# A change to a kernel

A Trainium2 kernel in raw Bass. Each change is traced through the code before it is run; then its result is given, and at the end why.

## The inputs

The reference program's inputs, by name, type and shape:

~~~text
x: float32 [50000, 128]
src: int32 [25000]
dst: int32 [25000]
edge_attr_64: float32 [25000, 64]
L0_gnn_W: float32 [128, 320]
L0_gnn_b: float32 [128]
L1_gnn_kernel: float32 [128, 128]
L1_gnn_kernel_attention: float32 [256, 1]
L2_gnn_W1l: float32 [128, 128]
L2_gnn_b1: float32 [128]
L2_gnn_W1r: float32 [128, 128]
L2_gnn_W2l: float32 [128, 128]
L2_gnn_b2: float32 [128]
L2_gnn_W2r: float32 [128, 128]
L3_gnn_qw: float32 [4, 128, 32]
L3_gnn_kw: float32 [4, 128, 32]
L3_gnn_ln_gamma: float32 [128]
L3_gnn_ln_beta: float32 [128]
L3_gnn_out_w: float32 [128, 128]
L3_gnn_out_b: float32 [128]
~~~

## The kernel

This version passes the check below. Parts that the changes do not touch are left out, as marked.

~~~python
import concourse.bass as bass
from concourse import mybir
from contextlib import ExitStack
P = 128
F = 128
FE = 64
N_NODES = 50000
N_EDGES = 25000
T = 196
FULL_P = N_EDGES // T
LAST_T = N_EDGES - FULL_P * T
SLOTS = P * T
J = 4
STEPS = T // J
DJ = 8
DENSE_FULL = N_NODES // (P * DJ)
# ... lines 17 to 22 stand in the diff
EPS = 1e-5
FAR = 1 << 20
PAD_NODE = 65535
LOW = 1e30
STEEP = 32.0
TIE = 11.0 / 128
# ... lines 29 to 35 stand in the diff
    def first_use(self):
        return isinstance(self.k, int) and self.k == 0
    def index(self):
        return 2 * self.k + self.b
class Back(Step):
    def index(self):
        return (2 * self.k + self.b) * -1 + (STEPS - 1)
def back(g):
    return Back(g.k, g.b)
def step(s):
    return Step(s // 2, s % 2, s % 4, s // 4)
class Signal:
    def __init__(self, sem, base, per):
        self.sem, self.base, self.per = sem, base, per
    def at(self, steps):
        return self.base + self.per * steps
class Ring:
    def __init__(self, sems, base, n, steps, dense=False):
        self.sems, self.base, self.n, self.dense = sems, base, n, dense
        self.end = [base[0] + 16 * n * ((steps + 1) // 2), base[1] + 16 * n * (steps // 2)]
        if dense:
            self.end[DENSE_FULL % 2] += 16 * n * (len(TAIL_PARTS) - 1)
def is_tail(g):
    return isinstance(g.k, int) and g.index() == DENSE_FULL
def parts(g):
    return TAIL_PARTS if is_tail(g) else ((0, P),)
class Quad:
    def __init__(self, sems, base, n, steps):
        self.sems, self.base, self.n = sems, base, n
        self.end = [base[q] + 16 * n * ((steps - q + 3) // 4) for q in range(4)]
def wait_quad(eng, quad, g):
    eng.wait_ge(quad.sems[g.q], 16 * quad.n * g.of4 + (quad.base[g.q] + 16 * quad.n))
def wait_done(eng, signal, g):
    eng.wait_ge(signal.sem, signal.per * g.index() + (signal.base + signal.per))
def wait_part(eng, signal, g, part):
    eng.wait_ge(signal.sem, signal.per * g.index() + (signal.base + part))
def wait_free(eng, signal, g):
    if not g.first_use():
        eng.wait_ge(signal.sem, signal.per * g.index() + (signal.base - signal.per))
    elif signal.base:
        eng.wait_ge(signal.sem, signal.base)
def wait_previous(eng, signal, g):
    if not (isinstance(g.k, int) and g.index() == 0 and signal.base == 0):
        eng.wait_ge(signal.sem, signal.per * g.index() + signal.base)
def wait_landed(eng, ring, g):
    if ring.dense and is_tail(g):
        eng.wait_ge(ring.sems[g.b], ring.end[g.b])
    else:
        eng.wait_ge(ring.sems[g.b], 16 * ring.n * g.k + (ring.base[g.b] + 16 * ring.n))
def wait_drained(eng, ring, g):
    if not g.first_use() or ring.base[g.b]:
        eng.wait_ge(ring.sems[g.b], 16 * ring.n * g.k + ring.base[g.b])
def wait_all(eng, ring):
    for b in range(2):
        eng.wait_ge(ring.sems[b], ring.end[b])
# ... lines 91 to 113 stand in the diff
        for lag, stage in stages:
            if 0 <= s - lag < STEPS:
                stage(step(s - lag))
def edges(*stages):
# ... lines 118 to 123 stand in the diff
    return (lag, stage, DENSE_STEPS)
def gnn_program(nc, x, src, dst, edge_attr, w0, b0, w_gat, att, w1l, b1, w1r, w2l, b2, w2r,
                qw, kw, gamma, beta, out_w, out_b, out):
    fp32 = mybir.dt.float32
    bf16 = mybir.dt.bfloat16
# ... lines 129 to 133 left out
    with ctx:
        def sb(name, shape, dt=fp32):
            return ctx.enter_context(nc.sbuf_tensor(name, shape, dt))
        def sem(name):
            return ctx.enter_context(nc.semaphore(name))
# ... lines 139 to 144 left out
        x1_table, x2_table, h1_table, x3_table = (table(f"{n}_table", SLOTS + N_NODES) for n in ("x1", "x2", "h1", "x3"))
        y_nodes = table("y_nodes", N_NODES)
# ... lines 147 to 158 left out
        def dense_p(g):
            return TAIL_P if is_tail(g) else P
        def node_rows(tab, base, g):
            pn = dense_p(g)
            rows = tab[bass.ds(g.index() * (P * DJ) + base, pn * DJ), :]
            return rows.rearrange("(p j) f -> p j f", p=pn)
# ... lines 165 to 230 left out
        node_in, node_sums, node_out, node_h1, node_y = (dense_ring(f"node_{n}", w) for n, w in (
# ... lines 232 to 240 left out
        gate = ring("gate")
# ... lines 242 to 244 left out
        same = [t[:, :, :, :].rearrange("p b j f -> p (b j f)").rearrange("p (j i) -> p j i", j=J) for t in (node_h1, node_y)]
# ... lines 246 to 249 left out
        earlier = sb("earlier", [P, (J - 1) * P + P])
        sums = ring("sums", ACC_W)
        key4 = sb("key4", [P, 2, 5, J])
        add_idx = sb("add_idx", [P, 2, J], i32)
        junk = sb("junk", [P, 2, J, F])
# ... lines 255 to 261 stand in the diff
        newton = sb("newton", [P, 2, 3, J + DJ])
        hit4 = sb("hit4", [P, 2, 2 * J])
        gaps = node_sums[:, :, :, :].rearrange("p b j f -> p (b j f)")[:, 0:2 * J * (T + 1)].rearrange("p (b j c) -> p b j c", b=2, j=J)
        src_row = node_h1[:, 0, :, :].rearrange("p j f -> p (j f)").rearrange("p (b e) -> p b e", b=2)
        past = same_bf[:, :, 0, :]
# ... lines 267 to 278 left out
        ea_tail = junk[0:LAST_T, 0, 0, 0:FE]
        fix_ready, dummies_zero = sem("fix_ready"), sem("dummies_zero")
        PER = {"accd": J, "spread": J, "dpe": 2, "dact": 2, "newton": 11}
        def norm(k, inverted=True):
            return [f"{k}_{n}" for n in ("bn", "ve", "rt", "nm")] + [f"{k}_rc"] * inverted
        LAYERS = {
            "nodes1": dict(front=["n_bn", "n_ve", "n_nm", "n_row"], rings=dict(n_in=1, n_out=1, n_zero=1), steps=DENSE_STEPS),
            "msg": dict(front=["probe", "dpe", "dact", "found", "tr_a", "cp_a", "tr_b", "cp_b", "tr_e", "cp_e", "mm", "sig", "msgd"],
                        back=["accd", "pre", "newd", "e_bn", "e_ve", "e_cn", "e_nm", "newton"],
                        rings=dict(gathered=J, eain=3, srow_in=1, dumped=1, stored=1), quads=dict(quad=J)),
            "gat": dict(front=["score", "e0", "e1", "e2", "expd", "msgd", "keyd", "bcd", "tr_a", "samed", "rep0", "rep1",
                               "rep2", "rep3", "mm", "cp_a", "mm2", "cp_b", "w_hi", "w_r1", "w_mid", "w_r2", "w_lo", "same_bf",
                               "spread"],
                        rings=dict(gathered=J, own=1), parts=dict(added=16 * J)),
            "x2": dict(front=["rcs", "rc0", "rc1", "pre", "newd"] + norm("e"), rings=dict(gathered=J, own=1, stored=1)),
            "nodes2": dict(front=["n_rcs", "n_rc0", "n_rc1", "n_pre", "x2tp", "x2tc", "h1p", "h1tc", "h1tp", "h1c", "yp", "y", "n_row"] + norm("n"),
# ... lines 295 to 301 stand in the diff
                         rings=dict(own=1, stored=1), quads=dict(quad=J)),
            "nodes4": dict(front=norm("n") + ["n_pre", "n_row"], rings=dict(n_in=1, n_out=1), steps=DENSE_STEPS),
            "att2": dict(front=["msgd"],
                         back=["accd", "rcp", "rcp2", "pre", "msg0", "tr_a", "cp_a", "mm", "pre2", "newd"]
                         + norm("n") + norm("a"),
                         rings=dict(qin=1, own=1, dumped=1, scattered=WJ), steps=WIDE_STEPS, per=dict(accd=WJ)),
        }
        sems, counts, flow = {}, {}, {}
        for layer, use in LAYERS.items():
            flow[layer] = {}
            steps = use.get("steps", STEPS)
            for kind, total in (("front", steps), ("back", steps + 1)):
                for n in use.get(kind, []):
                    if n not in sems:
                        sems[n], counts[n] = sem(n), 0
                    per = use.get("per", PER).get(n, 1)
                    flow[layer][n] = Signal(sems[n], counts[n], per)
                    counts[n] += per * total
# ... lines 320 to 326 stand in the diff
                    sems[n], counts[n] = sem4(n), [0, 0, 0, 0]
                flow[layer][n] = Quad(sems[n], counts[n], m, steps)
# ... lines 329 to 334 stand in the diff
        FIX, LAST_B = Step(STEPS // 2, STEPS % 2), (STEPS - 1) % 2
        WIDE_FIX, WIDE_LAST_B = Step(WIDE_STEPS // 2, WIDE_STEPS % 2), (WIDE_STEPS - 1) % 2
        own4 = [rows[:, b, :, :] for rows in (own_rows, own2_rows) for b in range(2)]
        src4 = [rows[:, b, :, :] for rows in (src_rows, sums) for b in range(2)]
        block = ctx.enter_context(nc.Block())
        def fours(ap, g):
            return ap[:, bass.ds(g.index() * J, J)]
# ... lines 342 to 346 left out
        def sevens(ap, g):
            return ap[:, bass.ds(g.index() * WJ, WJ)]
        def wide_rows(tab, width, g):
            v = tab[0:SLOTS, :].rearrange("(p t) f -> p t f", p=P)
            return v[:, bass.ds(g.index() * WJ, WJ), 0:width]
# ... lines 352 to 354 left out
        def _(sp):
# ... lines 356 to 360 left out
            for lo, hi in pieces:
                sp.dma_start(src_i[lo:hi, :], src_p[lo:hi]).then_inc(src_in, 16)
            sp.dma_start(src_i[FULL_P:P, 0:LAST_T], last_src).then_inc(src_in, 16)
            for lo, hi in pieces:
                sp.dma_start(dst_i[lo:hi, 1:T + 1], by_p[lo:hi]).then_inc(dst_in, 16)
            sp.dma_start(dst_i[FULL_P:P, 1:LAST_T + 1], last_dst).then_inc(dst_in, 16)
            for lo, hi in pieces:
                sp.dma_start(prev_i[lo + 1:hi + 1, :], by_p[lo:hi]).then_inc(dst_in, 16)
            with nc.allow_non_contiguous_dma(reason="one value a partition"):
                for lo, hi in ((0, 112), (112, FULL_P - 1)):
                    sp.dma_start(dst_i[lo:hi, T + 1:T + 2], by_p[lo + 1:hi + 1, 0:1]).then_inc(next_in, 16)
                sp.dma_start(dst_i[FULL_P - 1:FULL_P, T + 1:T + 2], last_dst[:, 0:1]).then_inc(next_in, 16)
# ... lines 373 to 388 left out
            sp.dma_start(ea_last[0:LAST_T, :], ea_tail).then_inc(tail_out, 16)
            sp.wait_ge(consts_made, 3)
            sp.dma_start(ea_last[LAST_T:T, :], zeros[0:T - LAST_T, 0:FE]).then_inc(tail_out, 16)
# ... lines 392 to 395 left out
            def dump_and_store(L, tab):
                def dump(g):
                    wait_done(sp, L["accd"], g)
                    sp.dma_start(acc_rows(g), acc[:, g.b, :, :]).then_inc(L["dumped"].sems[g.b], 16)
                def store(g):
                    wait_done(sp, L["newd"], g)
                    sp.dma_start(slot_rows(tab, g), new_rows[:, g.b, :, :]).then_inc(L["stored"].sems[g.b], 16)
                return dump, store
            def load_nodes(D, tab, base, used):
                def load(g):
                    wait_free(sp, D[used], g)
                    for lo, hi in parts(g):
                        sp.dma_start(node_in[lo:hi, g.b, :, :], node_rows(tab, base, g)[lo:hi]).then_inc(D["n_in"].sems[g.b], 16)
                return load
            def store_nodes(D, tab, base):
                def store(g):
                    wait_done(sp, D["n_row"], g)
                    for lo, hi in parts(g):
                        sp.dma_start(node_rows(tab, base, g)[lo:hi], node_out[lo:hi, g.b, :, :]).then_inc(D["n_out"].sems[g.b], 16)
                return store
            D = flow["nodes1"]
            def zero_sums(g):
                wait_drained(sp, D["n_zero"], g)
                sp.dma_start(sums_rows(g), zeros[:, :]).then_inc(D["n_zero"].sems[g.b], 16)
# ... lines 420 to 423 left out
            def load_src_row(g):
                wait_free(sp, L["probe"], g)
                settle(sp)
                sp.dma_start(src_row[:, g.b, :], src_line[bass.ds(g.index() * (J * P), J * P)].partition_broadcast(P))\
                    .then_inc(L["srow_in"].sems[g.b], 16)
            ea_v = edge_attr[0:cut, :].rearrange("(p t) f -> p (t f)", p=FULL_P)
            ea_end = ea_last.rearrange("(p t) f -> p (t f)", p=1)
            def load_ea(g):
                wait_free(sp, L["tr_e"], g)
                at = bass.ds(g.index() * (J * FE), J * FE)
                for lo, hi in ((0, 112), (112, FULL_P)):
                    sp.dma_start(ea_rows[lo:hi, g.b, :, :], ea_v[lo:hi, at]).then_inc(L["eain"].sems[g.b], 16)
                sp.dma_start(ea_rows[FULL_P:P, g.b, :, :], ea_end[:, at]).then_inc(L["eain"].sems[g.b], 16)
            dump, store = dump_and_store(L, x1_table)
            pipeline(sp, DENSE_FULL, edges((0, load_src_row), (0, load_ea)) + [nodes(0, load_nodes(D, x, 0, "n_row"))] + edges((2, dump), (3, store))
                     + [nodes(1, zero_sums), nodes(2, store_nodes(D, x1_table, SLOTS))])
            def load_own(L, signal, tab, to, ring):
                def load(g):
                    wait_free(sp, signal, g)
                    sp.dma_start(to[:, g.b, :, :], slot_rows(tab, g)).then_inc(ring.sems[g.b], 16)
# ... lines 444 to 447 left out
            def load_own_back(L, tab, to):
                def load(g):
                    wait_free(sp, L["spread"], g)
                    sp.dma_start(to[:, g.b, :, :], slot_rows(tab, back(g))).then_inc(L["own"].sems[g.b], 16)
                return load
            pipeline(sp, STEPS, edges((0, load_own_back(L, x1_table, own2_rows))))
            L, D = flow["x2"], flow["nodes2"]
            wait_all(sp, flow["nodes1"]["n_out"])
            sp.wait_ge(flow["gat"]["added"].sem, flow["gat"]["added"].at(STEPS))
            load_x1 = load_nodes(D, x1_table, SLOTS, "n_row")
            def load_x1_sums(g):
                wait_free(sp, D["n_pre"], g)
                for lo, hi in parts(g):
                    sp.dma_start(node_sums[lo:hi, g.b, :, :], node_rows(gat_sums, 0, g)[lo:hi]).then_inc(D["n_in"].sems[g.b], 16)
                load_x1(g)
            def store_h1(g):
                wait_done(sp, D["h1c"], g)
# ... lines 465 to 484 stand in the diff
            dump, store = dump_and_store(L, x3_table)
            h1_own = load_own(L, L["tr_b"], h1_table, own_rows, L["own"])
            x2_own = load_own(L, L["pre"], x2_table, own2_rows, L["own2"])
            def both(g):
                h1_own(g)
                x2_own(g)
# ... lines 491 to 496 stand in the diff
                wait_done(sp, L["newd"], g)
                sp.dma_start(slot_rows(q_rows, back(g)), new_rows[:, g.b, :, :]).then_inc(L["stored"].sems[g.b], 16)
            pipeline(sp, DENSE_FULL, edges((0, load_own_back(L, x3_table, own_rows))) + [nodes(0, load_nodes(D, x3_table, SLOTS, "n_row"))]
                     + edges((2, store_q)) + [nodes(2, store_nodes(D, out, 0))])
            L = flow["att2"]
            wait_all(sp, flow["att1"]["stored"])
            def load_q(g):
                wait_free(sp, L["msgd"], g)
                sp.dma_start(node_in[:, g.b, 0:WJ, :], wide_rows(q_rows, F, g)).then_inc(L["qin"].sems[g.b], 16)
            def dump_wide(g):
                wait_done(sp, L["accd"], g)
                sp.dma_start(wide_rows(acc_dump, ACC_W, g), wide_acc[g.b][:, 0:WJ, :]).then_inc(L["dumped"].sems[g.b], 16)
            def load_x3(g):
                wait_free(sp, L["pre2"], g)
                sp.dma_start(wide_own[g.b][:, 0:WJ, :], wide_rows(x3_table, F, g)).then_inc(L["own"].sems[g.b], 16)
            pipeline(sp, WIDE_STEPS, wide_edges((0, load_q), (1, dump_wide), (1, load_x3)))
# ... lines 513 to 515 left out
        def _(pool):
# ... lines 517 to 548 left out
            def gather(L, g, indices, tab, to, width=F):
                settle(pool)
                for j in range(J):
                    g_.indirect_dma_start(
                        out=to[:, g.b, j, 0:width], out_offset=None, in_=tab,
                        in_offset=bass.IndirectOffsetOnAxis(ap=indices(j), axis=0)).then_inc(L["gathered"].sems[g.b], 16)
            def gather4(L, g, indices, tab, to4, used):
                if g.index() >= 4:
                    pool.wait_ge(L[used].sem, L[used].at(g.index() - 3))
                for j in range(J):
                    g_.indirect_dma_start(
                        out=to4[g.q][:, j, 0:F], out_offset=None, in_=tab,
                        in_offset=bass.IndirectOffsetOnAxis(ap=indices(j), axis=0)).then_inc(L["quad"].sems[g.q], 16)
# ... lines 562 to 572 left out
            def fix_scatter(L, tab, idx, rows, n, out_ring="stored", made=new_rows[:, FIX.b, 0, :], steps=STEPS):
                wait_all(pool, L[out_ring])
                pool.wait_ge(L["newd"].sem, L["newd"].at(steps + 1))
# ... lines 576 to 591 left out
            wait_all(pool, flow["nodes1"]["n_out"])
# ... lines 593 to 598 left out
            def add_sums(g):
                wait_done(pool, G["cp_b"], g)
                wait_done(pool, G["rep2"], g)
                if not (isinstance(g.k, int) and g.index() == 0):
                    pool.wait_ge(G["added"].sem, G["added"].per * g.index())
# ... lines 604 to 621 left out
            wait_all(pool, flow["nodes2"]["n_out"])
            unrolled(pool, (0, gather_sources(L, x2_table[:, :])))
            n = fix_gather(L, fix_read, x2_table[:, :])
            fix_scatter(L, h1_table[:, :], fix_write, SLOTS, n)
            L = flow["sage2"]
            wait_all(pool, flow["nodes2"]["n_h1"])
            unrolled(pool, (0, gather_sources(L, h1_table[:, :])))
            n = fix_gather(L, fix_read, h1_table[:, :], x2_table[:, :])
# ... lines 630 to 635 stand in the diff
            L = flow["att2"]
            wait_all(pool, flow["nodes4"]["n_out"])
            def scatter_rows(g):
                wait_done(pool, L["newd"], g)
                settle(pool)
                for j in range(WJ):
                    t = g.index() * WJ + j
                    g_.indirect_dma_start(
                        out=out[:, :], out_offset=bass.IndirectOffsetOnAxis(ap=out_index[:, t:t + 1], axis=0),
                        in_=wide_new[:, g.b, j, :], in_offset=None,
                        bounds_check=N_NODES - 1, oob_is_err=False).then_inc(L["scattered"].sems[g.b], 16)
            for s in range(WIDE_STEPS):
                scatter_rows(step(s))
            n = fix_gather(L, fix_read, x3_table[:, :])
            fix_scatter(L, out[:, :], fix_out, N_NODES, n, "scattered", wide_new[:, WIDE_FIX.b, 0, :], WIDE_STEPS)
        @block.tensor
        def _(pe):
# ... lines 653 to 686 left out
            def carry(L, width, used, steps=STEPS, last=acc[:, LAST_B, J - 1, :]):
                pe.wait_ge(L["accd"].sem, L["accd"].at(steps))
                pe.wait_ge(used.sem, used.at(steps))
# ... lines 690 to 714 left out
            def probe(h):
                def make(g):
                    wait_done(pe, L["probe"], g)
                    wait_part(pe, L["dact"], g, h)
                    for i in range(2):
                        out_c, t = slice(i * (T + 1), (i + 1) * (T + 1)), 2 * h + i
                        lhs = past[:, g.b, t * P:(t + 1) * P]
                        te.matmul(ps[2][1][:, out_c], lhs, rise_hi[:, :], start=True, stop=False)
                        last = te.matmul(ps[2][1][:, out_c], lhs, rise_lo[:, :], start=False, stop=True)
                    last.then_inc(L["dpe"].sem, 1)
# ... lines 725 to 776 left out
            def nodes_y(g):
# ... lines 778 to 891 left out
        def _(act):
            sc = nc.scalar
            act.wait_ge(cols_in, 16 * 5)
            sc.activation(sbeta_col, beta_col, ACT.Silu).then_inc(act_prep, 1)
            def roots(L, k):
                def root(g, jn=None):
                    pn, jn = dense_p(g) if k == "n" else P, jn or (J if k == "e" else DJ)
                    wait_done(act, L[f"{k}_ve"], g)
                    at = NORM[k][1][0:pn, g.b, 0:jn]
                    sc.activation(at, at, ACT.Sqrt).then_inc(L[f"{k}_rt"].sem, 1)
                return root
            def normed_rows(L, k, rows, to, made, out_ring=None, used=(), root_of=None):
                def make(g, jn=None):
                    pn, jn = dense_p(g) if k == "n" else P, jn or (J if k == "e" else DJ)
                    root = root_of(g) if root_of else NORM[k][1][:, g.b, :]
                    if out_ring:
                        wait_drained(act, L[out_ring], g)
                    for signal in used:
                        wait_free(act, L[signal], g)
                    wait_done(act, L[f"{k}_nm"], g)
                    for j in range(jn):
                        last = sc.activation(to[0:pn, g.b, j, :], rows[0:pn, g.b, j, 0:F], ACT.Identity,
                                             bias=NORM[k][2][0:pn, g.b, j:j + 1], scale=root[0:pn, j:j + 1])
                    last.then_inc(L[made].sem, 1)
                return make
            def copy_out(L, g, bank, to, produced, copied, free, jn=J):
                wait_done(act, L[produced], g)
                wait_free(act, L[free], g)
                sc.activation(to[:, g.b, 0:jn * F], ps[bank][g.b][:, 0:jn * F], ACT.Copy).then_inc(L[copied].sem, 1)
            L = flow["msg"]
            def copy_ends(g):
# ... lines 923 to 925 left out
                sc.activation(t_e[0:FE, g.b, :], ps[2][0][0:FE, :], ACT.Copy).then_inc(L["cp_e"].sem, 1)
# ... lines 927 to 931 left out
            def count_past(h):
                def make(g):
                    if h == 0:
                        wait_free(act, L["found"], g)
                    wait_part(act, L["dpe"], g, h + 1)
                    for i in range(2):
                        j, at = 2 * h + i, i * (T + 1)
                        sc.activation(gaps[:, g.b, j, 0:T], ps[2][1][:, at:at + T], ACT.Tanh, bias=one_of(srcb, g, j), scale=-STEEP,
                                      accum_out=hit4[:, g.b, j:j + 1])
                    sc.activation(hit4[:, g.b, J + 2 * h:J + 2 * h + 2], ps[2][1][:, T:2 * T + 2:T + 1], ACT.Copy).then_inc(L["dact"].sem, 1)
# ... lines 942 to 949 left out
            def exp_scores(g):
# ... lines 951 to 953 left out
                sc.activation(edge4[:, g.b, 4, :], edge4[:, g.b, 3, :], ACT.Exp).then_inc(L["expd"].sem, 1)
# ... lines 955 to 967 left out
            def gat_copy_sums(g):
                wait_done(act, L["mm"], g)
                wait_free(act, L["mm2"], g)
                sc.activation(t_c[:, g.b, :], ps[2][g.b][:, :], ACT.Copy).then_inc(L["cp_a"].sem, 1)
            def gat_copy_projected(g):
                if not g.first_use():
                    act.wait_ge(L["added"].sem, L["added"].per * (g.index() - 1))
# ... lines 975 to 988 left out
            def nodes_copy_x2t(g):
                wait_done(act, D["x2tp"], g)
                wait_free(act, D["h1p"], g)
                for h, c in banks:
                    last = sc.activation(node_x2t[:, g.b, c], ps[0][h][:, :], ACT.Copy)
                last.then_inc(D["x2tc"].sem, 1)
            def nodes_relu(g):
                wait_done(act, D["h1p"], g)
                wait_free(act, D["h1tp"], g)
                for h, c in banks:
                    last = sc.activation(node_h1t[:, g.b, c], ps[1][h][:, :], ACT.Relu, bias=b1_col)
                last.then_inc(D["h1tc"].sem, 1)
            def nodes_copy_h1(g):
                pn = dense_p(g)
                wait_done(act, D["h1tp"], g)
                wait_drained(act, D["n_h1"], g)
                for h, _ in banks:
# ... lines 1006 to 1016 stand in the diff
                copy_out(L, g, 1, t_b, "tr_b", "cp_b", "mm", jn)
            def sage_relu(g, jn=J):
                wait_done(act, L["mm"], g)
                wait_free(act, L["mm2"], g)
                sc.activation(t_c[:, g.b, 0:jn * F], ps[2][g.b][:, 0:jn * F], ACT.Relu, bias=b1_col).then_inc(L["cp_c"].sem, 1)
            def h1_rows(g, jn=J):
                wait_done(act, L["mm2"], g)
                wait_drained(act, L["stored"], g)
# ... lines 1025 to 1033 stand in the diff
            L = flow["sage2"]
            new_x3, root = normed_rows(L, "e", pre, new_rows, "newd", "stored"), roots(L, "e")
            pipeline(act, STEPS, edges((3, new_x3), (2, root), (0, sage_copies)))
            sage_copies(FIX, 1)
            root(FIX, 1)
# ... lines 1039 to 1043 left out
            def queries_keys_out(g):
# ... lines 1045 to 1047 left out
                if g.first_use():
                    act.wait_ge(opened, 4)
                sc.activation(new_rows[:, g.b, :, :].rearrange("p j f -> p (j f)"), ps[2][g.b][:, :], ACT.Copy)\
                    .then_inc(L["newd"].sem, 1)
                wait_done(act, L["mm2"], g)
                sc.activation(gate[:, g.b, :, :].rearrange("p j f -> p (j f)"), ps[3][g.b][:, :], ACT.Copy,
                              scale=float(HID) ** -0.5).then_inc(L["cp_c"].sem, 1)
# ... lines 1055 to 1061 left out
            wait_all(act, flow["nodes4"]["n_out"])
            def silu(g, jn=WJ):
                wait_done(act, L["tr_a"], g)
                wait_free(act, L["mm"], g)
                for lo in range(0, jn, J):
                    n = min(J, jn - lo) * F
                    last = sc.activation(wide_t[g.b][:, lo * F:lo * F + n], ps[g.b][lo // J][:, 0:n], ACT.Silu,
                                         bias=beta_col, scale=gamma_col)
# ... lines 1070 to 1084 left out
        def _(dve):
# ... lines 1086 to 1091 left out
            first, last_ = d[:, 1:2], d[:, T:T + 1]
# ... lines 1093 to 1143 left out
            def stats(L, k, g, rows, pn, n):
                wait_free(dve, L[f"{k}_nm"], g)
                for j in range(0, n, 2):
                    last = v.bn_stats(NORM[k][0][0:pn, g.b, j:j + 2, :].rearrange("p j c -> p (j c)"),
                                      rows[0:pn, g.b, j:j + 2, 0:F].rearrange("p j f -> p f j"))
                last.then_inc(L[f"{k}_bn"].sem, 1)
            def variances(L, k, g, pn, n, root):
                wait_done(dve, L[f"{k}_bn"], g)
                v.tensor_scalar(root[0:pn, 0:n], NORM[k][0][0:pn, g.b, 0:n, 2], 1.0 / F, EPS, ALU.mult, ALU.add).then_inc(L[f"{k}_ve"].sem, 1)
# ... lines 1153 to 1157 left out
            def shift_of(L, k, g, pn, n, root):
                v.scalar_tensor_tensor(NORM[k][2][0:pn, g.b, 0:n], NORM[k][0][0:pn, g.b, 0:n, 1], -1.0, root, ALU.mult, ALU.mult)\
                    .then_inc(L[f"{k}_nm"].sem, 1)
# ... lines 1161 to 1163 left out
            def shifts(L, k, only_canon=False):
                def make(g, jn=None):
                    pn, jn = dense_p(g) if k == "n" else P, jn or (J if k == "e" else DJ)
                    at = NORM[k][1][0:pn, g.b, 0:jn]
                    wait_done(dve, L[f"{k}_rt"], g)
                    v.reciprocal(at, at).then_inc(L[f"{k}_rc"].sem, 1)
                    wait_done(dve, L[f"{k}_rc"], g)
                    if only_canon:
                        canon_only(L, g, at, jn)
                    shift_of(L, k, g, pn, jn, at)
                return make
            def node_moments(D):
                def make(g):
                    wait_landed(dve, D["n_in"], g)
                    wait_free(dve, D["n_row"], g)
                    moments((D, "n", g, node_in, dense_p(g), DJ))
                return make
# ... lines 1181 to 1294 left out
            def bias_parts(i, parts):
                def make(g):
                    for j in range(J):
                        last = v.scalar_tensor_tensor(parts[:, j, :], bias_lo[:, i, :], ident[0:3, 2:3], bias_mid[:, i, :], ALU.mult, ALU.add)
                    link(last)
# ... lines 1300 to 1396 left out
            def add_indices(g):
                if not g.first_use():
                    dve.wait_ge(L["added"].sem, L["added"].per * (g.index() - 1))
                wait_done(dve, L["rep3"], g)
                v.tensor_tensor(add_idx[:, g.b, :], key4[:, g.b, 4, :], dummy_rows[:, :], ALU.add).then_inc(L["rep2"].sem, 1)
            def weight_part(i):
                def make(g):
                    if i == 0:
                        wait_done(dve, L["expd"], g)
                        wait_free(dve, L["mm"], g)
                    if i:
                        wait_done(dve, L[("w_r1", "w_r2")[i - 1]], g)
                    left = w_left[:, g.b, i - 1, :] if i else edge4[:, g.b, 4, :]
                    v.tensor_copy(w_parts[:, g.b, i, :], left).then_inc(L[("w_hi", "w_mid", "w_lo")[i]].sem, 1)
                return make
            def weight_rest(i):
                def make(g):
                    wait_done(dve, L[("w_hi", "w_mid")[i]], g)
                    left = w_left[:, g.b, i - 1, :] if i else edge4[:, g.b, 4, :]
                    v.tensor_tensor(w_left[:, g.b, i, :], left, w_parts[:, g.b, i, :], ALU.subtract).then_inc(L[("w_r1", "w_r2")[i]].sem, 1)
# ... lines 1417 to 1423 left out
            def add_means(*works):
                for M, (rcs, rc0, rc1, made), g, rows, row_sums, recips, to, pn, jn in works:
                    v.tensor_reduce(recips[0:pn, g.b, 0, 0:jn], row_sums[0:pn, g.b, 0:jn, F:F + 3], axis=AX, op=ALU.add)\
                        .then_inc(M[rcs].sem, 1)
                for M, (rcs, rc0, rc1, made), g, rows, row_sums, recips, to, pn, jn in works:
                    wait_done(dve, M[rcs], g)
                    at = recips[0:pn, g.b, 0, 0:jn]
                    v.tensor_scalar_max(at, at, 1e-30).then_inc(M[rc0].sem, 1)
                for M, (rcs, rc0, rc1, made), g, rows, row_sums, recips, to, pn, jn in works:
                    wait_done(dve, M[rc0], g)
                    v.reciprocal(recips[0:pn, g.b, 1, 0:jn], recips[0:pn, g.b, 0, 0:jn]).then_inc(M[rc1].sem, 1)
                for M, (rcs, rc0, rc1, made), g, rows, row_sums, recips, to, pn, jn in works:
                    wait_done(dve, M[rc1], g)
# ... lines 1437 to 1439 left out
                    last.then_inc(M[made].sem, 1)
                for M, (rcs, rc0, rc1, made), g, *_ in works:
                    wait_done(dve, M[made], g)
            def make_x2(g):
                sums_works, norm_works = [], []
                if not (isinstance(g.k, int) and g.index() >= DENSE_STEPS):
                    wait_landed(dve, D["n_in"], g)
                    wait_free(dve, D["n_row"], g)
                    sums_works.append((D, ("n_rcs", "n_rc0", "n_rc1", "n_pre"), g, node_in, node_sums, node_recip, node_in, dense_p(g), DJ))
                    norm_works.append((D, "n", g, node_in, dense_p(g), DJ))
# ... lines 1450 to 1452 left out
                sums_works.append((L, ("rcs", "rc0", "rc1", "pre"), g, own_rows, sums, edge4, pre, P, J))
                norm_works.append((L, "e", g, pre, P, J))
                add_means(*sums_works)
                moments(*norm_works)
# ... lines 1457 to 1470 stand in the diff
            def means(g, jn=J):
                wait_done(dve, L["accd"], g)
                v.reciprocal(edge4[:, g.b, 5, 0:jn], acc[:, g.b, 0:jn, F]).then_inc(L["rcp"].sem, 1)
                wait_free(dve, L["tr_a"], g)
# ... lines 1475 to 1478 left out
            def sums_and_means(g):
                plain_sums(g)
                means(g)
            v.memset(sums[:, :, :, F:F + 1], 1.0).then_inc(ones_set, 1)
# ... lines 1483 to 1490 stand in the diff
            def x3_sums(g, jn=J):
                if g is not FIX:
                    wait_landed(dve, L["own2"], g)
                own = fix_own[:, 1, :] if g is FIX else own2_rows[:, g.b, :, :].rearrange("p j f -> p (j f)")
# ... lines 1495 to 1501 left out
            x3_shifts = shifts(L, "e", True)
# ... lines 1503 to 1505 left out
            pipeline(dve, STEPS, edges((3, x3_shifts), (0, sources_landed), run[0], (2, x3_sums), run[1], (2, x3_moments), run[2], run[3],
                                       (0, means)), per=4)
# ... lines 1508 to 1516 left out
            def products(g):
# ... lines 1518 to 1520 left out
                v.tensor_tensor(pre[:, g.b, :, :], new_rows[:, g.b, :, :], gate[:, g.b, :, :], ALU.mult).then_inc(L["pre"].sem, 1)
# ... lines 1522 to 1525 left out
            def nodes_x3_more(g):
                pn = dense_p(g)
                wait_landed(dve, D["n_in"], g)
                v.tensor_tensor(node_in[0:pn, g.b, :, :], node_in[0:pn, g.b, :, :],
                                local3_bc[0:pn, None, :].to_broadcast([pn, DJ, F]), ALU.add).then_inc(D["n_pre"].sem, 1)
            def nodes_x3_moments(g):
                pn = dense_p(g)
                wait_done(dve, D["n_pre"], g)
                wait_free(dve, D["n_row"], g)
                moments((D, "n", g, node_in, pn, DJ))
            def node_inverses(g):
                at = NORM["n"][1][0:dense_p(g), g.b, :]
                wait_done(dve, D["n_rt"], g)
                v.reciprocal(at, at).then_inc(D["n_rc"].sem, 1)
# ... lines 1540 to 1564 left out
            for i, pen in ((0, in_first), (2, slot)):
                for h in range(HEADS):
                    made = v.scalar_tensor_tensor(seg_max[:, :, h], pen[:, :], max_extra[:, i, h:h + 1], seg_max[:, :, h], ALU.add, ALU.max)
                link(made)
            for lo, hi in ((0, EARLY_EXP), (EARLY_EXP, T)):
                v.tensor_tensor(tmp_a[:, lo:hi, :], alpha[:, lo:hi, :], seg_max[:, lo:hi, :], ALU.subtract).then_inc(max_at, 1)
            dve.wait_ge(exp_made, 1)
            L = flow["att2"]
            def attended_rows(g):
# ... lines 1574 to 1581 left out
                v.tensor_copy(node_sums[:, g.b, 0:WJ, F:ACC_W], a).then_inc(L["msgd"].sem, 1)
# ... lines 1583 to 1616 left out
            def x4_half(lo):
                def add(g):
# ... lines 1619 to 1623 left out
                    made = v.tensor_tensor(node_y[:, g.b, lo:lo + n, :].rearrange("p j f -> p (j f)"), ps[2 + g.b][lo // J][:, 0:n * F],
# ... lines 1625 to 1628 left out
            def x4_pair(j):
                def make(g):
                    if j == 0:
                        wait_done(dve, L["pre2"], g)
                        wait_free(dve, L["a_nm"], g)
                    made = v.bn_stats(NORM["a"][0][:, g.b, j:j + 2, :].rearrange("p j c -> p (j c)"),
                                      node_y[:, g.b, j:j + 2, :].rearrange("p j f -> p f j"))
                    if j == DJ - 2:
                        made.then_inc(L["a_bn"].sem, 1)
# ... lines 1638 to 1640 left out
            def inverses(k):
                def make(g):
                    at = NORM[k][1][:, g.b, 0:DJ]
                    wait_done(dve, L[f"{k}_rt"], g)
                    v.reciprocal(at, at).then_inc(L[f"{k}_rc"].sem, 1)
                return make
            def shift_only(k):
                def make(g):
                    wait_done(dve, L[f"{k}_rc"], g)
                    shift_of(L, k, g, P, DJ, NORM[k][1][:, g.b, 0:DJ])
# ... lines 1651 to 1684 left out
~~~

## The check

Each version is built for the chip and then run in the instruction-level simulator with its race detector on. The run must end, and the outputs must be finite and agree with the reference within bounds. A version can fail by a data race, a semaphore race, a deadlock, NaN or inf, wrong values, a read of memory that it has not written, or a refusal by the build. The simulator fills memory that was never written with NaN and refuses most reads of bytes that still belong to an earlier tile. The race detector takes semaphore waits and drains, with what follows from them, as order. Queue order serves between TensorE's matmuls and transposes, except in the row-tile case below; on another engine it does not order a compute instruction's write after an earlier compute instruction's read, whatever the distance. It also counts as data races, when nothing orders them, two engines on one PSUM bank and 32-partition quadrant, reads included; two matmuls from different row tiles of one tiling mode into one bank and quadrant; and two Pool instructions in which different Q7 cores both read or both write the same 16 partitions, the cores being counted from each operand's start partition. A wait on an engine's compute instruction covers its earlier compute instructions. Most reads of SBUF or PSUM bytes last written under another tensor's name are refused, padding included.

## Change 1, to the kernel above

~~~diff
--- before.py
+++ after.py
@@ -17,6 +17,7 @@
 TAIL_P = (N_NODES - DENSE_FULL * P * DJ) // DJ
 DENSE_STEPS = DENSE_FULL + 1
 WJ = 7
+ODD_STEPS, EVEN_STEPS = DENSE_STEPS // 2, DENSE_STEPS // 2 + 1
 WIDE_STEPS = T // WJ
 TAIL_PARTS = ((0, TAIL_P // 16 * 16), (TAIL_P // 16 * 16, TAIL_P))
 HEADS, HID = 4, 32
@@ -29,7 +30,7 @@
 TIE_PART = 0.0040701
 HALF_UP = 1.5 * (1 << 23)
 MAGIC = 1597463007.0
-assert FULL_P == P - 1 and 0 < LAST_T < T and T % J == 0 and T % WJ == 0 and DENSE_FULL * P * DJ + TAIL_P * DJ == N_NODES
+assert DENSE_FULL % 2 == 0 and FULL_P == P - 1 and 0 < LAST_T < T and T % J == 0 and T % WJ == 0 and DENSE_FULL * P * DJ + TAIL_P * DJ == N_NODES
 class Step:
     def __init__(self, k, b, q=0, of4=0):
         self.k, self.b, self.q, self.of4 = k, b, q, of4
@@ -91,23 +92,29 @@
 def settle(eng):
     eng.nop(nofuse=True)
 def pipeline(eng, looped, stages, per=2):
-    longest = max(lag for lag, _, _ in stages)
+    longest = max(lag for lag, *_ in stages)
     def at(s):
-        for lag, stage, count in stages:
-            if 0 <= s - lag < count:
-                stage(step(s - lag))
+        for lag, stage, count, *half in stages:
+            t = s - lag
+            if half and t >= 0 and t % 2 == 0 and t // 2 < count:
+                stage(step(t // 2))
+            elif not half and 0 <= t < count:
+                stage(step(t))
     first = (longest + 3) // 2 * 2 if per == 2 else (longest + 5) // 4 * 4
     loops = (looped - first) // per
     for s in range(first):
         at(s)
     with eng.Fori(0, loops) as i:
         for h in range(per):
-            for lag, stage, count in stages:
+            for lag, stage, count, *half in stages:
                 if lag + count <= first:
                     continue
                 t = first + h - lag
-                stage(Step(i * (per // 2) + t // 2, t % 2, t % 4, i + t // 4))
-    for s in range(first + per * loops, max(lag + count for lag, _, count in stages)):
+                if not half:
+                    stage(Step(i * (per // 2) + t // 2, t % 2, t % 4, i + t // 4))
+                elif t % 2 == 0:
+                    stage(Step(i + t // 4, t // 2 % 2))
+    for s in range(first + per * loops, max(lag + count * (2 if half else 1) for lag, _, count, *half in stages)):
         at(s)
 def unrolled(eng, *stages):
     for s in range(max(lag for lag, _ in stages) + STEPS):
@@ -118,6 +125,19 @@
     return [(lag, stage, STEPS) for lag, stage in stages]
 def wide_edges(*stages):
     return [(lag, stage, WIDE_STEPS) for lag, stage in stages]
+class Odd(Step):
+    def index(self):
+        return (2 * self.k + self.b) * 2 + 1
+class Even(Step):
+    def index(self):
+        return self.k
+def odd_nodes(lag, stage):
+    return (lag, stage, ODD_STEPS, True)
+def even_only(stage):
+    def make(g):
+        if g.b == 0:
+            stage(g, Even(g.k, 0))
+    return make
 def once(lag, stage):
     return (lag, stage, 1)
 def nodes(lag, stage):
@@ -255,7 +275,7 @@
         t_a, t_b, t_c = (sb(n, [P, 2, J * F]) for n in ("t_a", "t_b", "t_c"))
         t_e = sb("t_e", [FE + 1, 2, J * P])
         NORM = {k: (sb(f"{k}_stats", [P, 2, n, 3]), sb(f"{k}_root", [P, 2, n]),
-                    sb(f"{k}_shift", [P, 2, n])) for k, n in (("e", J), ("a", DJ), ("n", DJ))}
+                    sb(f"{k}_shift", [P, 2, n])) for k, n in (("e", J), ("a", DJ), ("n", DJ), ("m", DJ))}
         edge4 = sb("edge4", [P, 2, 6, J])
         wide_recip = sb("wide_recip", [P, 2, DJ, HEADS])
         both_root = sb("both_root", [P, 2, J + DJ])
@@ -295,7 +315,8 @@
                            rings=dict(n_in=2, n_out=1, n_h1=1, n_y=1), steps=DENSE_STEPS),
             "sage1": dict(back=["accd", "rcp", "msgd", "tr_a", "cp_a", "tr_b", "cp_b", "mm", "cp_c", "mm2", "newd"],
                           rings=dict(own=1, dumped=1, stored=1), quads=dict(quad=J)),
-            "nodes3": dict(front=norm("n") + ["n_row"], rings=dict(n_in=1, n_out=1), steps=DENSE_STEPS),
+            "even3": dict(front=norm("m") + ["m_row"], rings={}, steps=EVEN_STEPS),
+            "nodes3": dict(front=norm("n") + ["n_row"], rings=dict(n_in=1, n_out=1), steps=ODD_STEPS),
             "sage2": dict(back=["accd", "rcp", "msgd", "tr_a", "cp_a", "tr_b", "cp_b", "mm", "pre", "newd", "e_cn"] + norm("e"),
                           rings=dict(own=1, own2=1, dumped=1, stored=1), quads=dict(quad=J)),
             "att1": dict(front=["spread", "tr_a", "cp_a", "tr_b", "cp_b", "mm", "mm2", "newd", "cp_c", "pre", "score"],
@@ -320,7 +341,7 @@
             for n, m in use["rings"].items():
                 if n not in sems:
                     sems[n], counts[n] = sem2(n), [0, 0]
-                flow[layer][n] = Ring(sems[n], counts[n], m, steps, n in ("n_in", "n_out", "n_h1", "n_y"))
+                flow[layer][n] = Ring(sems[n], counts[n], m, steps, n in ("n_in", "n_out", "n_h1", "n_y") and steps == DENSE_STEPS)
                 counts[n] = flow[layer][n].end
             for n, m in use.get("quads", {}).items():
                 if n not in sems:
@@ -329,6 +350,10 @@
                 counts[n] = flow[layer][n].end
             for n, per in use.get("parts", {}).items():
                 flow[layer][n] = Signal(sem(n), 0, per)
+        flow["nodes2"]["n_y"].end[0] = 0
+        even3_out = sem("even3_out")
+        EVEN3_STORED = 16 * (EVEN_STEPS - 1 + len(TAIL_PARTS))
+        x3_even = gate[:, :, :, :].rearrange("p b j f -> p (b j) f")
         LAYER_NO = {n: i for i, n in enumerate(("msg", "sage1", "sage2", "att2"))}
         EARLY_EXP = 4 * WJ
         FIX_OWN_AT = (16, 32, 64, 80)
@@ -465,20 +490,31 @@
                 for lo, hi in parts(g):
                     sp.dma_start(node_rows(h1_table, SLOTS, g)[lo:hi], node_h1[lo:hi, g.b, :, :]).then_inc(D["n_h1"].sems[g.b], 16)
             def store_y(g):
+                if g.b == 0:
+                    return
                 wait_done(sp, D["y"], g)
                 for lo, hi in parts(g):
                     sp.dma_start(node_rows(y_nodes, 0, g)[lo:hi], node_y[lo:hi, g.b, :, :]).then_inc(D["n_y"].sems[g.b], 16)
+            def store_even_x3(g, e):
+                wait_done(sp, flow["even3"]["m_row"], e)
+                for lo, hi in parts(g):
+                    sp.dma_start(node_rows(x3_table, SLOTS, g)[lo:hi], x3_even[lo:hi]).then_inc(even3_out, 16)
             _, store = dump_and_store(L, x2_table)
-            pipeline(sp, DENSE_FULL, [nodes(5, store_h1), nodes(5, store_y), nodes(3, store_nodes(D, x2_table, SLOTS))]
+            pipeline(sp, DENSE_FULL, [nodes(6, even_only(store_even_x3)), nodes(5, store_h1), nodes(5, store_y), nodes(3, store_nodes(D, x2_table, SLOTS))]
                      + edges((3, store), (0, load_own(L, L["pre"], x1_table, own_rows, L["own"]))) + [nodes(0, load_x1_sums)])
             L, D = flow["sage1"], flow["nodes3"]
             wait_all(sp, flow["x2"]["stored"])
             wait_all(sp, flow["nodes2"]["n_out"])
             wait_all(sp, flow["nodes2"]["n_y"])
             dump, store = dump_and_store(L, h1_table)
+            def load_odd_y(g):
+                wait_free(sp, D["n_row"], g)
+                sp.dma_start(node_in[:, g.b, :, :], node_rows(y_nodes, 0, Odd(g.k, g.b))).then_inc(D["n_in"].sems[g.b], 16)
+            def store_odd_x3(g):
+                wait_done(sp, D["n_row"], g)
+                sp.dma_start(node_rows(x3_table, SLOTS, Odd(g.k, g.b)), node_out[:, g.b, :, :]).then_inc(D["n_out"].sems[g.b], 16)
             pipeline(sp, DENSE_FULL, edges((0, load_own(L, L["tr_b"], x2_table, own_rows, L["own"])))
-                     + [nodes(0, load_nodes(D, y_nodes, 0, "n_row"))] + edges((1, dump))
-                     + [nodes(2, store_nodes(D, x3_table, SLOTS))] + edges((3, store)))
+                     + [odd_nodes(0, load_odd_y)] + edges((1, dump)) + [odd_nodes(2, store_odd_x3)] + edges((3, store)), per=4)
             L = flow["sage2"]
             wait_all(sp, flow["sage1"]["stored"])
             sp.wait_ge(fix_out_sem, 16 * 2)
@@ -491,6 +527,7 @@
             pipeline(sp, STEPS, edges((0, both), (1, dump), (4, store)))
             L, D = flow["att1"], flow["nodes4"]
             wait_all(sp, flow["nodes3"]["n_out"])
+            sp.wait_ge(even3_out, EVEN3_STORED)
             wait_all(sp, flow["sage2"]["stored"])
             sp.wait_ge(fix_out_sem, 16 * 3)
             def store_q(g):
@@ -630,6 +667,7 @@
             fix_scatter(L, x3_table[:, :], fix_write, SLOTS, n)
             L = flow["att1"]
             wait_all(pool, flow["nodes3"]["n_out"])
+            pool.wait_ge(even3_out, EVEN3_STORED)
             def gather_x3(g):
                 gather4(L, g, lambda j: at_tile(row_i, back(g), j), x3_table[:, :], src4, "tr_a")
             unrolled(pool, (0, gather_x3))
@@ -1006,11 +1044,25 @@
                     last = sc.activation(node_h1[0:pn, g.b, h * J:(h + 1) * J, :].rearrange("p j f -> p (j f)"),
                                          ps[2][h][0:pn, :], ACT.Copy)
                 last.then_inc(D["h1c"].sem, 1)
+            M = flow["even3"]
+            def even_root(g, e):
+                wait_done(act, M["m_ve"], e)
+                at = NORM["m"][1][0:dense_p(g), 0, :]
+                sc.activation(at, at, ACT.Sqrt).then_inc(M["m_rt"].sem, 1)
+            def even_x3(g, e):
+                pn = dense_p(g)
+                if not e.first_use():
+                    act.wait_ge(even3_out, 16 * e.k)
+                wait_done(act, M["m_nm"], e)
+                for j in range(DJ):
+                    last = sc.activation(x3_even[0:pn, j, :], node_y[0:pn, 0, j, :], ACT.Identity,
+                                         bias=NORM["m"][2][0:pn, 0, j:j + 1], scale=NORM["m"][1][0:pn, 0, j:j + 1])
+                last.then_inc(M["m_row"].sem, 1)
             pipeline(act, DENSE_FULL, [
                 nodes(3, nodes_copy_x2t), nodes(4, nodes_copy_h1), nodes(3, nodes_relu),
                 nodes(2, normed_rows(D, "n", node_in, node_out, "n_row", "n_out", ("x2tp", "y")))]
                 + edges((2, normed_rows(L, "e", pre, new_rows, "newd", "stored")))
-                + [nodes(1, roots(D, "n"))] + edges((1, roots(L, "e"))))
+                + [nodes(5, even_only(even_root)), nodes(5, even_only(even_x3)), nodes(1, roots(D, "n"))] + edges((1, roots(L, "e"))))
             L = flow["sage1"]
             def sage_copies(g, jn=J):
                 copy_out(L, g, 0, t_a, "tr_a", "cp_a", "mm", jn)
@@ -1025,9 +1077,9 @@
                 sc.activation(new_rows[:, g.b, 0:jn, :].rearrange("p j f -> p (j f)"), ps[3][g.b][:, 0:jn * F], ACT.Copy)\
                     .then_inc(L["newd"].sem, 1)
             D = flow["nodes3"]
-            pipeline(act, DENSE_FULL, [nodes(1, roots(D, "n"))] + edges((2, h1_rows))
-                     + [nodes(1, normed_rows(D, "n", node_in, node_out, "n_row", "n_out"))]
-                     + edges((1, sage_relu), (0, sage_copies)))
+            pipeline(act, DENSE_FULL, [odd_nodes(1, roots(D, "n"))] + edges((2, h1_rows))
+                     + [odd_nodes(1, normed_rows(D, "n", node_in, node_out, "n_row", "n_out"))]
+                     + edges((1, sage_relu), (0, sage_copies)), per=4)
             sage_copies(FIX, 1)
             sage_relu(FIX, 1)
             h1_rows(FIX, 1)
@@ -1457,14 +1509,30 @@
             def nodes_y(g):
                 pn = dense_p(g)
                 wait_done(dve, D["yp"], g)
-                wait_drained(dve, D["n_y"], g)
+                if g.b:
+                    wait_drained(dve, D["n_y"], g)
+                else:
+                    wait_previous(dve, flow["even3"]["m_row"], Even(g.k, 0))
                 for h in range(2):
                     rows = slice(h * J, (h + 1) * J)
                     last = v.tensor_tensor(node_y[0:pn, g.b, rows, :].rearrange("p j f -> p (j f)"), ps[3][h][0:pn, :],
                                            node_out[0:pn, g.b, rows, :].rearrange("p j f -> p (j f)"), ALU.add)
                 last.then_inc(D["y"].sem, 1)
-            pipeline(dve, DENSE_FULL, [nodes(2, shifts(D, "n"))] + edges((2, shifts(L, "e"))) + [nodes(4, nodes_y)]
-                     + edges((1, make_x2)))
+            M = flow["even3"]
+            def even_shifts(g, e):
+                pn, at = dense_p(g), NORM["m"][1][0:dense_p(g), 0, :]
+                wait_done(dve, M["m_rt"], e)
+                v.reciprocal(at, at).then_inc(M["m_rc"].sem, 1)
+                wait_done(dve, M["m_rc"], e)
+                shift_of(M, "m", e, pn, DJ, at)
+            def even_moments(g, e):
+                pn = dense_p(g)
+                wait_done(dve, D["y"], g)
+                wait_previous(dve, M["m_row"], e)
+                stats(M, "m", e, node_y, pn, DJ)
+                variances(M, "m", e, pn, DJ, NORM["m"][1][:, 0, :])
+            pipeline(dve, DENSE_FULL, [nodes(2, shifts(D, "n"))] + edges((2, shifts(L, "e"))) + [nodes(5, even_only(even_shifts))]
+                     + [nodes(4, nodes_y), nodes(4, even_only(even_moments))] + edges((1, make_x2)))
             def plain_sums(g):
                 wait_quad(dve, L["quad"], g)
                 running_sums(L, g, None, F + 1, src4)
@@ -1483,8 +1551,8 @@
             dve.wait_ge(ones_set, 1)
             L = flow["sage1"]
             D = flow["nodes3"]
-            pipeline(dve, DENSE_FULL, edges((0, plain_sums)) + [nodes(1, shifts(D, "n"))] + edges((0, means))
-                     + [nodes(0, node_moments(D))], per=4)
+            pipeline(dve, DENSE_FULL, edges((0, plain_sums)) + [odd_nodes(1, shifts(D, "n"))] + edges((0, means))
+                     + [odd_nodes(0, node_moments(D))], per=4)
             fix_sums(L, F + 1, 2)
             means(FIX, 1)
             L = flow["sage2"]
~~~

### Trace

1. The hunks in order.
- Constants: DENSE_FULL = 50000 // 1024 = 48, TAIL_P = 106, DENSE_STEPS = 49, so ODD_STEPS = 24 and EVEN_STEPS = 25. The assert adds that 48 is even.
- `pipeline` takes a fourth stage field, "half". New helpers are `Odd`, `Even`, `odd_nodes` and `even_only`.
- `NORM` gains "m". A layer "even3" is added (m_bn, m_ve, m_rt, m_nm, m_rc, m_row). "nodes3" shrinks to 24 steps. The `Ring` dense flag now also needs 49 steps.
- `n_y` end[0] = 0. New semaphore `even3_out`, constant `EVEN3_STORED`, and view `x3_even` of `gate`.
- SP: `store_y` skips even g, even x3 rows are stored at lag 6, sage1 loads and stores odd tiles with per=4, and att1 waits on `even3_out`. Pool gains the same wait.
- Act: `even_root` and `even_x3` at lag 5; sage1 uses odd stages with per=4.
- DVE: `nodes_y` waits on m_row for even g, `even_shifts` runs at lag 5 and `even_moments` at lag 4; sage1 uses odd stages.

2. Half stages: do they cover nodes 0 to 23 exactly once? SP sage1 has longest lag 3, so first = 8//4*4 = 8 and loops = 10, covering s = 8..47. At lag 2, `Step(i + t // 4, t // 2 % 2)` with i = 0 and h = 0 has t = 6, giving k = 1, b = 1, node 3. The prologue reached t = 4 (node 2) at s = 6, so there is no gap. The last loop trip reaches t = 44 (node 22), and s = 48 gives t = 46 (node 23). Act and DVE have first = 4. At lag 1, s = 47 gives t = 46, node 23; at lag 0, s = 46 gives node 23. Coverage is exact.

3. Ring and signal counts. nodes3 rings have 24 steps, so each half ends 16*12 = 192 above its base, matching 12 loads per buffer. `n_y` end[1] = 16*24 = 384, matching 24 odd stores. end[0] = 0 makes `wait_all` wait for 0, which is met at once. `EVEN3_STORED` = 16*(24 + 2) = 416; 24 single stores and two tail parts give 26*16 = 416. These agree.

4. Operands. `gate` rows are used as [P, J, F] per b, so "p (b j) f" gives eight rows of F, equal to DJ. The `NORM["m"]` tensors add 192 + 64 + 64 = 320 bytes a partition; the whole SBUF total cannot be formed from the printed lines. Seven semaphores are added. The activations read and write SBUF, which is legal. Other users of `gate` in this phase may stand in lines left out.

5. Single-buffered "m" statistics: could `even_moments` for e overwrite what e-1 still needs? `wait_previous(dve, M["m_row"], e)` asks m_row >= k, so `even_x3(k-1)` has finished, and that waited on m_nm of k-1. Stats, root and shift are then all read. `wait_previous(dve, flow["even3"]["m_row"], Even(g.k, 0))` in `nodes_y` likewise protects node_y[:, 0]. `even_x3` waits `16 * e.k`, which is all earlier stores of `x3_even`. No race appears here.

6. Could the waits just added form a cycle between the Act and DVE queues in the x2/nodes2 pipeline? The Trainium skill states that ScalarE and VectorE queues are strict FIFO, so a blocked wait holds everything behind it on that queue. Stage order at one s is list order, by `for lag, stage, count, *half in stages`.

DVE order at each s:
- shifts n (lag 2)
- shifts e (lag 2)
- `even_shifts` (lag 5, even g)
- `nodes_y` (lag 4)
- `even_moments` (lag 4, even g)
- `make_x2` (lag 1)

Act order at each s:
- copy_x2t (lag 3)
- copy_h1 (lag 4)
- relu (lag 3)
- normed n (lag 2)
- normed e (lag 2)
- `even_root` (lag 5)
- `even_x3` (lag 5)
- roots n (lag 1)
- roots e (lag 1)

7. First even tile, g = 0, at s = 5. This lies in the prologue on both engines, since longest is 5 and first = (5+3)//2*2 = 8.

On DVE at s = 4, `nodes_y(0)` runs and y becomes 1, then `even_moments(0)` raises m_bn and m_ve to 1. At s = 5 DVE does shifts n for g = 3 and shifts e for g = 3, then `even_shifts(0)`: `wait_done(dve, M["m_rt"], e)`, which needs m_rt >= 1. `nodes_y(1)` comes after it in the same step.

On Act at s = 5, normed n runs for g = 3. Its call passes `("x2tp", "y")` as `used`, so it executes `wait_free(act, L[signal], g)` for y. g.k = 1 is not a first use, so the value is 1*3 + (0 - 1) = 2. The signal y occurs only in nodes2, so its base is 0. Act therefore needs y >= 2, which is `nodes_y(1)`. `even_root(0)`, the only increment of m_rt, stands later in Act's list.

8. Does anything else release either side? y is raised only by `last.then_inc(D["y"].sem, 1)` in `nodes_y`, once per g, and after s = 4 its count is 1. m_rt is raised only in `even_root`. DVE waits for m_rt 1 before it reaches `nodes_y(1)`; Act waits for y 2 before it reaches `even_root(0)`. Neither can move. Before the change DVE at s = 5 went from shifts e straight to `nodes_y(1)`, so Act's wait was met.

9. Could Act reach `even_root(0)` earlier, at s = 4? Its lag is 5, so g = s - 5 is first 0 at s = 5. The cycle is in the printed order and does not depend on timing. Later even tiles repeat it: at s = 2k+3 Act's normed n(2k+1) needs y(2k-1), behind `even_shifts(2k-2)`.

10. Remaining places. In sage1, node_out[:, 0] is rewritten by Act only after its own `even_x3` of g = 48, which waited on m_nm and so on the last `nodes_y` read. In att1, SP and Pool both wait for 416 before x3 rows are read. These would be sound, but lie behind the stall.

11. Weighing: the certain fault on every schedule is the crossed wait at s = 5 between `even_shifts(0)` on DVE and normed n(3) on Act. No race or bad value was found that would be met before it. The forecast is a run that stops in the nodes2 phase, with DVE waiting on m_rt and Act waiting on y.

Verdict before the run: it deadlocks (chance of passing: 3 in 100).

### Result

The version deadlocked.

~~~text
DeadlockException: Deadlock detected!
simulate(): machine quiescent with 44 timeline(s) still parked — deadlock:
  core 0 I-10205: parked on SemWait { wait: SyncWait { sync_type: semaphore, id: 214, ant_name: Some("y"), wait_mode: sem_ge_imm, wait_value: Some(2), wait_reg: None }, receive_overhead_ns: 4 }
  core 0 I-14123: parked on SemWait { wait: SyncWait { sync_type: semaphore, id: 225, ant_name: Some("m_rt"), wait_mode: sem_ge_imm, wait_value: Some(1), wait_reg: None }, receive_overhead_ns: 7 }
  core 0 I-4292: parked on SemWait { wait: SyncWait { sync_type: semaphore, id: 154, ant_name: Some("pre"), wait_mode: sem_ge_imm, wait_value: Some(55), wait_reg: None }, receive_overhead_ns: 8 }
  core 0 I-457: parked on SemWait { wait: SyncWait { sync_type: semaphore, id: 133, ant_name: Some("n_row"), wait_mode: sem_ge_imm, wait_value: Some(53), wait_reg: None }, receive_overhead_ns: 0 }
  core 0 I-8381: parked on SemWait { wait: SyncWait { sync_type: semaphore, id: 214, ant_name: Some("y"), wait_mode: sem_ge_reg, wait_value: None, wait_reg: Some("PE_tmp_8375") }, receive_overhead_ns: 29 }
[cut]
~~~

## Trying a fix

Steps 7 and 8 found this: I-14123 (`m_rt` >= 1) is `even_shifts(0)`, and I-10205 (`y` >= 2) is normed n(3). The cut list's other parked waits are likely followers. `even_root` must precede normed n; moving it on Act keeps DVE's order.

~~~diff
--- before.py
+++ after.py
@@ -1061,7 +1061,8 @@
             pipeline(act, DENSE_FULL, [
                 nodes(3, nodes_copy_x2t), nodes(4, nodes_copy_h1), nodes(3, nodes_relu),
+                nodes(5, even_only(even_root)),
                 nodes(2, normed_rows(D, "n", node_in, node_out, "n_row", "n_out", ("x2tp", "y")))]
                 + edges((2, normed_rows(L, "e", pre, new_rows, "newd", "stored")))
-                + [nodes(5, even_only(even_root)), nodes(5, even_only(even_x3)), nodes(1, roots(D, "n"))] + edges((1, roots(L, "e"))))
+                + [nodes(5, even_only(even_x3)), nodes(1, roots(D, "n"))] + edges((1, roots(L, "e"))))
             L = flow["sage1"]
             def sage_copies(g, jn=J):
~~~

`even_root(0)` needs only `m_ve`, raised by DVE at s = 4. It then releases `even_shifts(0)`, `nodes_y(1)` and Act's wait for `y` >= 2; later even tiles follow the same order. `even_x3` still finishes before `nodes_y` of the next even tile needs `m_row`. No count or space changes. The remaining risk is a second fault, chiefly another user of `gate` or a PE wait in lines left out; the printed counts and waits hold, so a pass is likely. Chance of passing: 82 in 100.

The patched version passed the check.

The run confirms that `even_root` placed ahead of normed n ends the stall; the patched version was not run on a chip. The patch cures the fault and gives up Act's freedom to start normed n and normed e before `even_root`. "`even_root` must precede normed n" is too strong: with Act's old order, `even_shifts` could instead follow `nodes_y` in DVE's list. The change's other hunks passed together, none tested alone.

## Why change 1 failed

The deciding rule comes from the Trainium skill's PSUM page: ScalarE and VectorE queues are strict FIFO, so a blocked wait holds what follows it. Before the change, no wait in DVE's list ahead of `nodes_y` at one s depended on work that Act does behind normed n at that same s: the two `shifts` stages, at lag 2, use roots that Act made one s earlier. The cycle is removed, not hidden. A chip would hang too: the debugging page names unsatisfiable semaphore waits as a cause of hangs.

The trace in hindsight. Steps 6 to 8 decided it and hold. The recounts hold too: first = 8, 416 for `EVEN3_STORED`, 384 for `n_y`, 320 bytes and seven semaphores. Step 4 left other users of `gate` and the SBUF total to lines left out. The patched version settles both doubts for the simulator and build only, since its edits touch neither. The trace named no second fault, and none showed in the run.

To carry over. When a stage that answers another engine's wait is added to software-pipelined stage lists, walk both engines' lists in issue order, at one s and from one s to the next, and check that no earlier stage on the answering engine waits for something the asking engine does only after its own wait.
